# First version of the full recommender kernel: on-device edge sort, three propagation layers, language-model branch and batch scoring, in raw Bass with hand-written semaphores

A Trainium2 kernel in raw Bass, reviewed for correctness before it was run.

## The reference

~~~python
import numpy as np
import jax
import jax.numpy as jnp
def _softmax(x, axis=-1):
    return jax.nn.softmax(x, axis=axis)
def _gelu(x):
    return jax.nn.gelu(x, approximate=True)
def _silu(x):
    return jax.nn.silu(x)
def _sigmoid(x):
    return jax.nn.sigmoid(x)
def _layernorm(x, axis=-1, eps=1e-05):
    m = jnp.mean(x, axis=axis, keepdims=True)
    v = jnp.var(x, axis=axis, keepdims=True)
    return (x - m) / jnp.sqrt(v + eps)
def _scatter_add(tgt, idx, src, axis=0):
    return tgt.at[idx].add(src)
def _segment_sum(src, seg, n):
    return jax.ops.segment_sum(src, seg, n)
kernel_name = 'mk_rec_standalone_d1_rec_r8_c1280c'
def setup_inputs(seed: int=0):
    np.random.seed(seed)
    _w = jnp.asarray
    def _rec_inputs():
        import jax
        import jax.numpy as jnp
        _rk = jax.random.key(seed)
        r_users = jax.random.randint(jax.random.fold_in(_rk, 1), (1024,), 72, 99964, jnp.int32)
        r_items = jax.random.randint(jax.random.fold_in(_rk, 2), (1024,), 69, 199973, jnp.int32)
        return (r_users, r_items)
    r_users, r_items = _rec_inputs()
    def _L0_rec_setup():
        import jax, jax.numpy as jnp
        import numpy as np
        N_USERS = 12500
        N_ITEMS = 25000
        N_NODES = N_USERS + N_ITEMS
        NNZ = 375000
        DIM = 64
        LM_DIM = 64
        M_PHI = 1000
        N_LAYERS = 3
        SELECTED_K = 1000
        BATCH = 1024
        def _l2norm(x, eps=1e-12):
            return x / jnp.maximum(jnp.linalg.norm(x, axis=1, keepdims=True), eps)
        def _spmm(rows, cols, vals, x):
            return jax.ops.segment_sum(vals[:, None] * x[cols], rows, num_segments=N_NODES)
        key = jax.random.key(seed)
        ks = jax.random.split(key, 12)
        users = jax.random.randint(ks[0], (BATCH,), 0, N_USERS, dtype=jnp.int32)
        items = jax.random.randint(ks[1], (BATCH,), 0, N_ITEMS, dtype=jnp.int32)
        user_emb = 0.1 * jax.random.normal(ks[2], (N_USERS, DIM), jnp.float32)
        item_emb = 0.1 * jax.random.normal(ks[3], (N_ITEMS, DIM), jnp.float32)
        rows = jax.random.randint(ks[4], (NNZ,), 0, N_NODES, dtype=jnp.int32)
        cols = jax.random.randint(ks[5], (NNZ,), 0, N_NODES, dtype=jnp.int32)
        vals = jax.random.uniform(ks[6], (NNZ,), jnp.float32) * 0.1
        phi3 = jax.random.normal(ks[7], (N_USERS, DIM), jnp.float32) * 0.05
        phi4 = jax.random.normal(ks[8], (DIM, M_PHI), jnp.float32) * 0.05
        phi2 = jax.random.normal(ks[9], (N_USERS, M_PHI), jnp.float32) * 0.05
        user_lm_T = _l2norm(jax.random.normal(ks[10], (M_PHI, LM_DIM), jnp.float32))
        item_lm = _l2norm(jax.random.normal(ks[11], (N_ITEMS, LM_DIM), jnp.float32))
        return {'users': users, 'items': items, 'user_emb': user_emb, 'item_emb': item_emb, 'rows': rows, 'cols': cols, 'vals': vals, 'phi3': phi3, 'phi4': phi4, 'phi2': phi2, 'user_lm_T': user_lm_T, 'item_lm': item_lm}
    _L0_rec_all = _L0_rec_setup()
    _L0_rec_in = {k: v for k, v in _L0_rec_all.items() if k in ('user_emb', 'item_emb', 'rows', 'cols', 'vals', 'phi3', 'phi4', 'phi2', 'user_lm_T', 'item_lm')}
    del _L0_rec_all
    return {'r_users': r_users, 'r_items': r_items, 'L0_rec_user_emb': _L0_rec_in['user_emb'], 'L0_rec_item_emb': _L0_rec_in['item_emb'], 'L0_rec_rows': _L0_rec_in['rows'], 'L0_rec_cols': _L0_rec_in['cols'], 'L0_rec_vals': _L0_rec_in['vals'], 'L0_rec_phi3': _L0_rec_in['phi3'], 'L0_rec_phi4': _L0_rec_in['phi4'], 'L0_rec_phi2': _L0_rec_in['phi2'], 'L0_rec_user_lm_T': _L0_rec_in['user_lm_T'], 'L0_rec_item_lm': _L0_rec_in['item_lm']}
def reference(r_users, r_items, L0_rec_user_emb, L0_rec_item_emb, L0_rec_rows, L0_rec_cols, L0_rec_vals, L0_rec_phi3, L0_rec_phi4, L0_rec_phi2, L0_rec_user_lm_T, L0_rec_item_lm):
    import jax
    import jax.numpy as jnp
    def _L0_rec_ref(users, items, user_emb, item_emb, rows, cols, vals, phi3, phi4, phi2, user_lm_T, item_lm):
        import jax, jax.numpy as jnp
        import numpy as np
        N_USERS = 12500
        N_ITEMS = 25000
        N_NODES = N_USERS + N_ITEMS
        NNZ = 375000
        DIM = 64
        LM_DIM = 64
        M_PHI = 1000
        N_LAYERS = 3
        SELECTED_K = 1000
        BATCH = 1024
        def _l2norm(x, eps=1e-12):
            return x / jnp.maximum(jnp.linalg.norm(x, axis=1, keepdims=True), eps)
        def _spmm(rows, cols, vals, x):
            return jax.ops.segment_sum(vals[:, None] * x[cols], rows, num_segments=N_NODES)
        all_emb = jnp.concatenate([user_emb, item_emb], axis=0)
        acc = all_emb
        e = all_emb
        for _ in range(N_LAYERS):
            e = _spmm(rows, cols, vals, e)
            acc = acc + e
        light_out = acc / (N_LAYERS + 1)
        users_id_emb = light_out[:N_USERS]
        items_id_emb = light_out[N_USERS:]
        k = SELECTED_K
        phi1 = phi3 @ phi4
        ulm_t = user_lm_T[:k]
        user_lm = 0.1 * (phi1[:, :k] @ ulm_t) + 0.9 * (phi2[:, :k] @ ulm_t)
        gamma_id = jnp.sum(users_id_emb[users] * items_id_emb[items], axis=1)
        gamma_lm = jnp.sum(user_lm[users] * item_lm[items], axis=1)
        return 0.5 * gamma_id + gamma_lm
    y = _L0_rec_ref(r_users, r_items, L0_rec_user_emb, L0_rec_item_emb, L0_rec_rows, L0_rec_cols, L0_rec_vals, L0_rec_phi3, L0_rec_phi4, L0_rec_phi2, L0_rec_user_lm_T, L0_rec_item_lm)
    return y
_drawn_inputs = setup_inputs
def setup_inputs(seed=0):
    import zlib
    import numpy as np
    out = dict(_drawn_inputs(seed))
    spreads = {}
    factors = {'L0_rec_user_emb': 5.663,
     'L0_rec_item_emb': 4.475,
     'L0_rec_vals': 8.0,
     'L0_rec_phi3': 3.19,
     'L0_rec_phi4': 5.081}
    for name, (base, spread) in spreads.items():
        noise = np.random.default_rng([zlib.crc32(name.encode()), seed]).standard_normal(out[name].shape)
        drawn = base * np.exp(spread * noise) if base else spread * noise
        out[name] = jnp.asarray(drawn.astype(out[name].dtype))
    for name, factor in factors.items():
        out[name] = (out[name] * factor).astype(out[name].dtype)
    return out
~~~

## The kernel

A first version; none has passed the check yet.

The kernel counting-sorts 375,000 edges by destination block of 128 nodes. It builds one-hot histograms on the PE, keeps running ranks in PSUM across five streams, and scatters three-word records (row within block, value, table index) to DRAM. Each of the three layers then gathers source rows per 128-edge chunk, multiplies them by a value-weighted selector matrix, and adds the product to the SBUF accumulator at an offset read from a chunk map. The language-model score is computed for the 1024 batch users only, and the final dot products combine gathered rows of all four tables.

~~~python
import numpy as np
import concourse.bass as bass
from concourse import mybir
from contextlib import ExitStack
def rec_kernel(nc, r_users, r_items, user_emb, item_emb, rows, cols, vals, phi3, phi4, phi2, user_lm_T,
               item_lm, out):
    f32, f16, i32 = mybir.dt.float32, mybir.dt.float16, mybir.dt.int32
    ALU = mybir.AluOpType
    ACT = mybir.ActivationFunctionType
    AX = mybir.AxisListType
    P = 128
    N_USERS, DIM = user_emb.shape
    N_ITEMS = item_emb.shape[0]
    N_NODES = N_USERS + N_ITEMS
    NNZ = rows.shape[0]
    BATCH = r_users.shape[0]
    M_PHI = phi2.shape[1]
    LAYERS = 3
    BLOCKS = -(-N_NODES // P)
    BUCKETS = BLOCKS + 1
    STREAMS = 5
    FULL = NNZ // P
    TAIL = NNZ - FULL * P
    SCOLS = -(-(FULL + 1) // (2 * STREAMS)) * 2
    COLS = SCOLS * STREAMS
    SBODIES = SCOLS // 2
    HALF = 8
    CHUNKS = -(-((COLS * P + BUCKETS * (P - 1)) // P) // (2 * HALF)) * 2 * HALF
    BODIES = CHUNKS // (2 * HALF)
    MAPCOLS = -(-CHUNKS // P)
    GROUPS = BATCH // P
    KT = 8
    CREDIT = 1
    KS = M_PHI // KT
    tables = [nc.dram_tensor(f"table{l}", (P * BUCKETS, DIM), f32, kind="Internal").ap() for l in range(LAYERS + 1)]
    sorted_dram = nc.dram_tensor("sorted_edges", (P * CHUNKS, 3), f32, kind="Internal").ap()
    map_dram = nc.dram_tensor("chunk_map", (MAPCOLS * P,), i32, kind="Internal").ap()
    ctx = ExitStack()
    with ctx:
        def sb(name, shape, dt=f32):
            return ctx.enter_context(nc.sbuf_tensor(name, shape, dt))
        def pb(name, shape, dt=f32):
            return ctx.enter_context(nc.psum_tensor(name, shape, dt))
        def sem(name):
            return ctx.enter_context(nc.semaphore(name))
        acc = sb("acc", [P, BUCKETS * DIM])
        raw_rows = acc[:, 0:COLS].bitcast(i32)
        raw_cols = acc[:, COLS:2 * COLS].bitcast(i32)
        raw_vals = acc[:, 2 * COLS:3 * COLS]
        scratch_i = acc[:, 3 * COLS:4 * COLS].bitcast(i32)
        hi = acc[:, 4 * COLS:5 * COLS]
        rec = sb("rec", [P, COLS, 3])
        rec_s = rec[:, :, :].rearrange("p (s c) f -> p s c f", s=STREAMS)
        srt = sb("srt", [P, CHUNKS, 3])
        phi2_g = srt[:, :, :].rearrange("p c f -> p (c f)")[:, 0:GROUPS * M_PHI].rearrange("p (g m) -> p g m", g=GROUPS)
        free_words = [0]
        def late(shape):
            width = int(np.prod(shape[1:]))
            at = free_words[0]
            free_words[0] += width
            assert free_words[0] <= COLS * 3
            flat = rec[:, :, :].rearrange("p c f -> p (c f)")[0:shape[0], at:at + width]
            if len(shape) == 2:
                return flat
            names = "abc"[:len(shape) - 1]
            return flat.rearrange(f"p ({' '.join(names)}) -> p {' '.join(names)}", **dict(zip(names, shape[1:])))
        iota_i = sb("iota_i", [P, BUCKETS], i32)
        iota_b = sb("iota_b", [P, BUCKETS], f16)
        iota_r = sb("iota_r", [P, P])
        tmap_i = sb("tmap_i", [P, MAPCOLS], i32)
        tmap = sb("tmap", [P, MAPCOLS])
        ident = sb("ident", [P, P])
        ones = sb("ones", [P, P], f16)
        below = sb("below", [P, P], f16)
        rest = sb("rest", [P, P], f16)
        onehot = sb("onehot", [P, 2, STREAMS, BUCKETS], f16)
        picked = sb("picked", [P, BUCKETS])
        pos = sb("pos", [P, 2, STREAMS])
        pos_i = sb("pos_i", [P, 2, STREAMS], i32)
        pos_lo = sb("pos_lo", [P, 2, STREAMS], i32)
        pos_hi = sb("pos_hi", [P, 2, STREAMS], i32)
        pos_out = sb("pos_out", [P, 2, STREAMS], i32)
        rec_out = sb("rec_out", [P, 2, STREAMS, 3])
        base = sb("base", [P, STREAMS + 1, BUCKETS])
        cnt = sb("cnt", [P, BUCKETS])
        cnt_i = sb("cnt_i", [P, BUCKETS], i32)
        nch_i = sb("nch_i", [P, BUCKETS], i32)
        nch = sb("nch", [P, BUCKETS])
        ends = sb("ends", [P, BUCKETS])
        zero_b = sb("zero_b", [P, BUCKETS])
        blk = sb("blk", [P, MAPCOLS])
        blk_i = sb("blk_i", [P, MAPCOLS], i32)
        chunk_map = sb("chunk_map_sb", [1, MAPCOLS * P], i32)
        idx = sb("idx", [P, 2, HALF], i32)
        got = late([P, 2, HALF, DIM])
        sel = late([P, 2, HALF, P])
        r_i = sb("r_i", [P, 2, GROUPS], i32)
        r_f = sb("r_f", [P, 2, GROUPS])
        r_neg = sb("r_neg", [P, 2, GROUPS])
        r_c = sb("r_c", [P, 2, GROUPS])
        r_idx = sb("r_idx", [P, 2, GROUPS], i32)
        n_i = sb("n_i", [P, 2, GROUPS], i32)
        n_lo = sb("n_lo", [P, 2, GROUPS], i32)
        n_hi = sb("n_hi", [P, 2, GROUPS], i32)
        t_idx = sb("t_idx", [P, 2, GROUPS], i32)
        phi3_g = sb("phi3_g", [P, GROUPS, DIM])
        ilm_g = sb("ilm_g", [P, GROUPS, DIM])
        phi4_sb = sb("phi4_sb", [DIM, M_PHI])
        ulm = sb("ulm", [KS, KT, DIM])
        phi4T = late([KS, KT, DIM])
        w1 = late([DIM, DIM])
        ulm9 = late([KS, KT, DIM])
        featT = late([P, KT + 1, P])
        user_lm = late([P, GROUPS, DIM])
        gamma_lm = sb("gamma_lm", [P, GROUPS])
        gamma_id = sb("gamma_id", [P, GROUPS])
        result = sb("result", [P, GROUPS])
        light = late([P, 2 * GROUPS, DIM])
        banks = [pb(f"bank{i}", [P, 512]) for i in range(8)]
        count = [banks[s][:, 0:BUCKETS] for s in range(STREAMS)]
        s_load = sem("s_load")
        s_tab0 = sem("s_tab0")
        s_batch = sem("s_batch")
        s_lmw = sem("s_lmw")
        s_const = sem("s_const")
        s_vconst = sem("s_vconst")
        s_tail = sem("s_tail")
        s_prep = sem("s_prep")
        s_ridx = sem("s_ridx")
        s_lmg = sem("s_lmg")
        s_hoh = [sem(f"s_hoh{h}") for h in range(2)]
        s_hused = [sem(f"s_hused{h}") for h in range(2)]
        s_zsrt = sem("s_zsrt")
        s_base = sem("s_base")
        s_roh = [sem(f"s_roh{h}") for h in range(2)]
        s_rank = [sem(f"s_rank{h}") for h in range(2)]
        s_read = [sem(f"s_read{h}") for h in range(2)]
        s_rused = [sem(f"s_rused{h}") for h in range(2)]
        s_recs = [sem(f"s_recs{h}") for h in range(2)]
        s_pos = [sem(f"s_pos{h}") for h in range(2)]
        s_pc = sem("s_pc")
        s_scat = [sem(f"s_scat{h}") for h in range(2)]
        s_mapo = sem("s_mapo")
        s_map = sem("s_map")
        s_srt = sem("s_srt")
        s_idx = [[sem(f"s_idx{l}{h}") for h in range(2)] for l in range(LAYERS)]
        s_got = [[sem(f"s_got{l}{h}") for h in range(2)] for l in range(LAYERS)]
        s_sel = [[sem(f"s_sel{l}{h}") for h in range(2)] for l in range(LAYERS)]
        s_prod = [[sem(f"s_prod{l}{h}") for h in range(2)] for l in range(LAYERS)]
        s_free = [[sem(f"s_free{l}{h}") for h in range(2)] for l in range(LAYERS)]
        s_zacc = sem("s_zacc")
        s_add = sem("s_add")
        s_tab = sem("s_tab")
        s_fin = sem("s_fin")
        s_light = sem("s_light")
        s_ft = sem("s_ft")
        s_ftc = sem("s_ftc")
        s_lm = sem("s_lm")
        s_lmc = sem("s_lmc")
        s_out = sem("s_out")
        block = ctx.enter_context(nc.Block())
        U0 = N_USERS // P
        UR = N_USERS - U0 * P
        I0 = P - UR
        IB = (N_ITEMS - I0) // P
        IR = N_ITEMS - I0 - IB * P
        @block.sync
        def _(sp):
            sp.wait_ge(s_tail, 3)
            for raw, dram in ((raw_rows, rows), (raw_cols, cols), (raw_vals, vals)):
                sp.dma_start(raw[:, 0:FULL], dram[0:FULL * P].rearrange("(p n) -> p n", p=P)).then_inc(s_load, 16)
                sp.dma_start(raw[0:TAIL, FULL:FULL + 1], dram[FULL * P:NNZ].rearrange("(p n) -> p n", n=1)).then_inc(s_load, 16)
            sp.dma_start(r_i[:, 0, :], r_users.rearrange("(p g) -> p g", g=GROUPS)).then_inc(s_batch, 16)
            sp.dma_start(r_i[:, 1, :], r_items.rearrange("(p g) -> p g", g=GROUPS)).then_inc(s_batch, 16)
            sp.dma_start(phi4_sb[:, :], phi4).then_inc(s_lmw, 16)
            sp.dma_start(ulm[:, :, :], user_lm_T.rearrange("(c k) d -> k c d", k=KS)).then_inc(s_lmw, 16)
            sp.wait_ge(s_vconst, 1)
            sp.dma_start(sorted_dram.rearrange("(p c) f -> p (c f)", p=P),
                         srt[:, :, :].rearrange("p c f -> p (c f)")).then_inc(s_zsrt, 16)
            t0 = tables[0].rearrange("(p b) d -> p b d", p=P)
            sp.dma_start(t0[:, 0:U0, :], user_emb[0:U0 * P, :].rearrange("(b p) d -> p b d", p=P)).then_inc(s_tab0, 16)
            sp.dma_start(t0[0:UR, U0, :], user_emb[U0 * P:N_USERS, :]).then_inc(s_tab0, 16)
            sp.dma_start(t0[UR:P, U0, :], item_emb[0:I0, :]).then_inc(s_tab0, 16)
            sp.dma_start(t0[:, U0 + 1:U0 + 1 + IB, :], item_emb[I0:I0 + IB * P, :].rearrange("(b p) d -> p b d", p=P)).then_inc(s_tab0, 16)
            sp.dma_start(t0[0:IR, U0 + 1 + IB, :], item_emb[I0 + IB * P:N_ITEMS, :]).then_inc(s_tab0, 16)
            sp.wait_ge(s_mapo, 1)
            sp.dma_start(map_dram.rearrange("(p j) -> p j", p=P), blk_i[:, :]).then_inc(s_map, 16)
            sp.wait_ge(s_map, 16)
            sp.dma_start(chunk_map[0:1, :], map_dram.rearrange("(a n) -> a n", a=1)).then_inc(s_map, 16)
            for h in range(2):
                sp.wait_ge(s_scat[h], 16 * STREAMS * SBODIES)
            sp.dma_start(srt[:, :, :].rearrange("p c f -> p (c f)"),
                         sorted_dram.rearrange("(p c) f -> p (c f)", p=P)).then_inc(s_srt, 16)
            for l in range(LAYERS):
                sp.wait_ge(s_add, CREDIT + CHUNKS * (l + 1))
                sp.dma_start(tables[l + 1].rearrange("(p b) d -> p (b d)", p=P), acc[:, :]).then_inc(s_tab, 16)
            sp.wait_ge(s_fin, 1)
            sp.dma_start(out.rearrange("(p g) -> p g", g=GROUPS), result[:, :]).then_inc(s_out, 16)
            sp.wait_ge(s_out, 16)
        @block.gpsimd
        def _(pool):
            pool.iota(iota_i[:, :], pattern=[[1, BUCKETS]], base=0, channel_multiplier=0).then_inc(s_const, 1)
            pool.iota(tmap_i[:, :], pattern=[[1, MAPCOLS]], base=0, channel_multiplier=MAPCOLS).then_inc(s_const, 1)
            pool.memset(ones[:, :], 1.0).then_inc(s_const, 1)
            pool.memset(ident[:, :], 0.0).then_inc(s_const, 1)
            pool.wait_ge(s_const, 4)
            pool.affine_select(out=ident[:, :], in_=ident[:, :], compare_op=ALU.not_equal, fill=1.0,
                               base=0, pattern=[[-1, P]], channel_multiplier=1).then_inc(s_const, 1)
            pool.affine_select(out=below[:, :], in_=ones[:, :], compare_op=ALU.is_gt, fill=0.0,
                               base=0, pattern=[[1, P]], channel_multiplier=-1).then_inc(s_const, 1)
            pool.affine_select(out=rest[:, :], in_=ones[:, :], compare_op=ALU.is_ge, fill=0.0,
                               base=0, pattern=[[-1, P]], channel_multiplier=1).then_inc(s_const, 1)
            pool.wait_ge(s_ridx, 1)
            for g in range(GROUPS):
                for dst, src, side in ((phi3_g[:, g, :], phi3, 0), (ilm_g[:, g, :], item_lm, 1)):
                    pool.indirect_dma_start(dst, None, src, bass.IndirectOffsetOnAxis(r_idx[:, side, g:g + 1], 0))\
                        .then_inc(s_lmg, 16)
            pool.wait_ge(s_zsrt, 16)
            with pool.Fori(0, SBODIES) as i:
                for h in range(2):
                    pool.wait_ge(s_recs[h], i + 1)
                    pool.wait_ge(s_pos[h], i + 1)
                    pool.nop(nofuse=True)
                    for s in range(STREAMS):
                        pool.indirect_dma_start(sorted_dram, bass.IndirectOffsetOnAxis(pos_out[:, h, s:s + 1], 0),
                                                rec_out[:, h, s, :], None).then_inc(s_scat[h], 16)
            pool.wait_ge(s_tab0, 80)
            for l in range(LAYERS):
                if l:
                    pool.wait_ge(s_tab, 16 * l)
                with pool.Fori(0, BODIES) as k:
                    for h in range(2):
                        pool.wait_ge(s_idx[l][h], k + 1)
                        pool.nop(nofuse=True)
                        for j in range(HALF):
                            pool.indirect_dma_start(got[:, h, j, :], None, tables[l],
                                                    bass.IndirectOffsetOnAxis(idx[:, h, j:j + 1], 0))\
                                .then_inc(s_got[l][h], 16)
            pool.wait_ge(s_add, CREDIT + CHUNKS * LAYERS)
            for g in range(GROUPS):
                pool.indirect_dma_start(phi2_g[:, g, :], None, phi2,
                                        bass.IndirectOffsetOnAxis(r_idx[:, 0, g:g + 1], 0)).then_inc(s_lmg, 16)
            pool.wait_ge(s_tab, 16 * LAYERS)
            for l in range(LAYERS + 1):
                for side in range(2):
                    for g in range(GROUPS):
                        pool.indirect_dma_start(acc[:, ((l * 2 + side) * GROUPS + g) * DIM:((l * 2 + side) * GROUPS + g + 1) * DIM],
                                                None, tables[l],
                                                bass.IndirectOffsetOnAxis(t_idx[:, side, g:g + 1], 0)).then_inc(s_light, 16)
        @block.scalar
        def _(act):
            act.wait_ge(s_prep, 8)
            def stage_records(i, h, first):
                if not first:
                    act.wait_ge(s_scat[h], i * (16 * STREAMS))
                act.activation(rec_out[:, h, :, :], rec_s[:, :, bass.ds(i * 2 + h, 1), :].rearrange("p s c f -> p s (c f)"), ACT.Copy)\
                   .then_inc(s_recs[h], 1)
            for h in range(2):
                stage_records(0, h, True)
            with act.Fori(1, SBODIES) as i:
                for h in range(2):
                    stage_records(i, h, False)
            act.wait_ge(s_srt, 16)
            for l in range(LAYERS):
                with act.Fori(0, BODIES) as k:
                    for h in range(2):
                        act.wait_ge(s_prod[l][h], k + 1)
                        act.activation(idx[:, h, :], srt[:, bass.ds(k * (2 * HALF) + h * HALF, HALF), 2:3].rearrange("p c f -> p (c f)"), ACT.Copy)\
                           .then_inc(s_idx[l][h], 1)
        @block.tensor
        def _(pe):
            pe.wait_ge(s_const, 7)
            def histogram(i, h, first):
                pe.wait_ge(s_hoh[h], i + 1)
                for s in range(STREAMS):
                    last = pe.matmul(count[s], ones[:, :], onehot[:, h, s, :], start=first, stop=False, skip_group_check=True)
                last.then_inc(s_hused[h], 1)
            histogram(0, 0, True)
            histogram(0, 1, False)
            with pe.Fori(1, SBODIES) as i:
                for h in range(2):
                    histogram(i, h, False)
            pe.wait_ge(s_base, 1)
            for s in range(STREAMS):
                pe.matmul(count[s], ident[:, :], base[:, s, :], start=True, stop=False, skip_group_check=True)
            with pe.Fori(0, SBODIES) as i:
                for h in range(2):
                    pe.wait_ge(s_roh[h], i + 1)
                    for s in range(STREAMS):
                        pe.matmul(count[s], below[:, :], onehot[:, h, s, :], start=False, stop=False, skip_group_check=True)\
                          .then_inc(s_rank[h], 1)
                    for s in range(STREAMS):
                        pe.wait_ge(s_read[h], i * STREAMS + s + 1)
                        last = pe.matmul(count[s], rest[:, :], onehot[:, h, s, :], start=False, stop=False, skip_group_check=True)
                    last.then_inc(s_rused[h], 1)
            for l in range(LAYERS):
                for h in range(2):
                    pe.sem_inc(s_prod[l][h], 1)
                with pe.Fori(0, BODIES) as k:
                    for h in range(2):
                        pe.wait_ge(s_sel[l][h], k + 1)
                        pe.wait_ge(s_free[l][h], k + 1)
                        pe.wait_ge(s_got[l][h], k * (16 * HALF) + 16 * HALF)
                        for j in range(HALF):
                            last = pe.matmul(banks[h][:, j * DIM:(j + 1) * DIM], sel[:, h, j, :], got[:, h, j, :], start=True, stop=True)
                        last.then_inc(s_prod[l][h], 1)
            pe.wait_ge(s_lmw, 32)
            for c in range(KT):
                last = pe.transpose(banks[2][0:KS, c * DIM:(c + 1) * DIM], phi4_sb[:, c * KS:(c + 1) * KS], ident[0:DIM, 0:DIM])
            last.then_inc(s_lm, 1)
            pe.wait_ge(s_lmc, 1)
            for c in range(KT):
                last = pe.matmul(banks[3][0:DIM, 0:DIM], phi4T[:, c, :], ulm[:, c, :], start=(c == 0), stop=(c == KT - 1))
            last.then_inc(s_lm, 1)
            pe.wait_ge(s_lmg, 16 * 3 * GROUPS)
            pe.wait_ge(s_lmc, 3)
            for g in range(GROUPS):
                if g:
                    pe.wait_ge(s_ftc, g)
                for c in range(4):
                    pe.transpose(banks[4][0:KS, c * P:(c + 1) * P], phi2_g[:, g, c * KS:(c + 1) * KS], ident[:, :])
                for c in range(4):
                    pe.transpose(banks[5][0:KS, c * P:(c + 1) * P], phi2_g[:, g, (c + 4) * KS:(c + 5) * KS], ident[:, :])
                pe.transpose(banks[6][0:DIM, 0:P], phi3_g[:, g, :], ident[:, :]).then_inc(s_ft, 1)
                pe.wait_ge(s_ftc, g + 1)
                for c in range(KT):
                    pe.matmul(banks[7][:, g * DIM:(g + 1) * DIM], featT[0:KS, c, :], ulm9[:, c, :], start=(c == 0), stop=False, skip_group_check=True)
                pe.matmul(banks[7][:, g * DIM:(g + 1) * DIM], featT[0:DIM, KT, :], w1[:, :], start=False, stop=True, skip_group_check=True)\
                  .then_inc(s_lm, 1)
        @block.vector
        def _(dve):
            steps = [0]
            def step(ins):
                steps[0] += 1
                ins.then_inc(s_prep, 1)
                dve.wait_ge(s_prep, steps[0])
            dve.memset(raw_rows[:, FULL:COLS], BLOCKS * P).then_inc(s_tail, 1)
            dve.memset(raw_cols[:, FULL:COLS], 0).then_inc(s_tail, 1)
            dve.memset(raw_vals[:, FULL:COLS], 0.0).then_inc(s_tail, 1)
            dve.memset(srt[:, :, :], 0.0).then_inc(s_vconst, 1)
            dve.memset(zero_b[:, :], 0.0).then_inc(s_vconst, 1)
            dve.wait_ge(s_batch, 32)
            mark = sem("s_rchain")
            n = [0]
            def rstep(ins):
                n[0] += 1
                ins.then_inc(mark, 1)
                dve.wait_ge(mark, n[0])
            for side, size in ((0, N_USERS), (1, N_ITEMS)):
                rstep(dve.tensor_copy(r_f[:, side, :], r_i[:, side, :]))
                rstep(dve.tensor_scalar(r_neg[:, side, :], r_f[:, side, :], 0.0, float(size), ALU.is_lt, ALU.mult))
                rstep(dve.tensor_tensor(r_c[:, side, :], r_f[:, side, :], r_neg[:, side, :], ALU.add))
                rstep(dve.tensor_scalar(r_f[:, side, :], r_c[:, side, :], 0.0, float(size - 1), ALU.max, ALU.min))
                rstep(dve.tensor_copy(r_idx[:, side, :], r_f[:, side, :]))
                rstep(dve.tensor_scalar(n_i[:, side, :], r_f[:, side, :], float(N_USERS * side), None, ALU.add))
            rstep(dve.tensor_scalar(n_lo[:, :, :], n_i[:, :, :], P - 1, None, ALU.bitwise_and))
            rstep(dve.tensor_scalar(n_hi[:, :, :], n_i[:, :, :], 7, None, ALU.arith_shift_right))
            rstep(dve.scalar_tensor_tensor(t_idx[:, :, :], n_lo[:, :, :], float(BUCKETS), n_hi[:, :, :], ALU.mult, ALU.add))
            dve.sem_inc(s_ridx, 1)
            dve.wait_ge(s_const, 7)
            step(dve.tensor_copy(iota_b[:, :], iota_i[:, :]))
            step(dve.tensor_copy(iota_r[:, :], iota_i[:, 0:P]))
            step(dve.tensor_copy(tmap[:, :], tmap_i[:, :]))
            dve.wait_ge(s_load, 96)
            step(dve.tensor_scalar(scratch_i, raw_rows, 7, None, ALU.arith_shift_right))
            step(dve.tensor_copy(hi, scratch_i))
            def one_hots(i, h, into):
                for s in range(STREAMS):
                    last = dve.tensor_scalar(onehot[:, h, s, :], iota_b[:, :], hi[:, bass.ds(i * 2 + (h + s * SCOLS), 1)], None, ALU.is_equal)
                last.then_inc(into[h], 1)
            for h in range(2):
                one_hots(0, h, s_hoh)
            with dve.Fori(1, SBODIES) as i:
                for h in range(2):
                    dve.wait_ge(s_hused[h], i)
                    one_hots(i, h, s_hoh)
            step(dve.tensor_scalar(scratch_i, raw_rows, P - 1, None, ALU.bitwise_and))
            step(dve.tensor_copy(rec[:, :, 0], scratch_i))
            step(dve.tensor_scalar(scratch_i, raw_cols, P - 1, None, ALU.bitwise_and))
            step(dve.tensor_scalar(raw_rows, raw_cols, 7, None, ALU.arith_shift_right))
            step(dve.scalar_tensor_tensor(rec[:, :, 2], scratch_i, float(BUCKETS), raw_rows, ALU.mult, ALU.add))
            step(dve.tensor_copy(rec[:, :, 1], raw_vals))
            assert steps[0] >= 8
            for h in range(2):
                dve.wait_ge(s_hused[h], SBODIES)
            step(dve.tensor_copy(base[:, 1, :], count[0]))
            for s in range(1, STREAMS):
                step(dve.tensor_tensor(base[:, s + 1, :], base[:, s, :], count[s], ALU.add))
            step(dve.tensor_scalar(cnt_i[:, :], base[:, STREAMS, :], float(P - 1), None, ALU.add))
            step(dve.tensor_scalar(nch_i[:, :], cnt_i[:, :], 7, None, ALU.arith_shift_right))
            step(dve.tensor_copy(nch[:, :], nch_i[:, :]))
            step(dve.tensor_tensor_scan(ends[:, :], nch[:, :], zero_b[:, :], 0.0, ALU.add, ALU.add))
            step(dve.tensor_tensor(cnt[:, :], ends[:, :], nch[:, :], ALU.subtract))
            step(dve.tensor_scalar(base[:, 0, :], cnt[:, :], float(P), None, ALU.mult))
            for s in range(1, STREAMS):
                step(dve.tensor_tensor(base[:, s, :], base[:, s, :], base[:, 0, :], ALU.add))
            dve.sem_inc(s_base, 1)
            for j in range(MAPCOLS):
                step(dve.tensor_scalar(picked[:, :], ends[:, :], tmap[:, j:j + 1], 0.0, ALU.is_le, ALU.add, accum_out=blk[:, j:j + 1]))
            step(dve.tensor_scalar(blk_i[:, :], blk[:, :], float(BUCKETS - 1), float(DIM), ALU.min, ALU.mult))
            dve.sem_inc(s_mapo, 1)
            pchain = [0]
            def places(i, h, first, nth):
                for s in range(STREAMS):
                    dve.wait_ge(s_rank[h], i * STREAMS + s + 1)
                    dve.scalar_tensor_tensor(picked[:, :], iota_b[:, :], hi[:, bass.ds(i * 2 + (h + s * SCOLS), 1)], count[s],
                                             ALU.is_equal, ALU.mult, accum_out=pos[:, h, s:s + 1]).then_inc(s_read[h], 1)
                dve.wait_ge(s_read[h], i * STREAMS + STREAMS)
                dve.tensor_copy(pos_i[:, h, :], pos[:, h, :]).then_inc(s_pc, 1)
                dve.wait_ge(s_pc, nth * 3 + 1)
                dve.tensor_scalar(pos_lo[:, h, :], pos_i[:, h, :], P - 1, None, ALU.bitwise_and).then_inc(s_pc, 1)
                dve.tensor_scalar(pos_hi[:, h, :], pos_i[:, h, :], 7, None, ALU.arith_shift_right).then_inc(s_pc, 1)
                dve.wait_ge(s_pc, nth * 3 + 3)
                if not first:
                    dve.wait_ge(s_scat[h], i * (16 * STREAMS))
                dve.scalar_tensor_tensor(pos_out[:, h, :], pos_lo[:, h, :], float(CHUNKS), pos_hi[:, h, :], ALU.mult, ALU.add)\
                   .then_inc(s_pos[h], 1)
            one_hots(0, 0, s_roh)
            one_hots(0, 1, s_roh)
            places(0, 0, True, 0)
            dve.wait_ge(s_rused[0], 1)
            one_hots(1, 0, s_roh)
            places(0, 1, True, 1)
            dve.wait_ge(s_rused[1], 1)
            one_hots(1, 1, s_roh)
            places(1, 0, False, 2)
            with dve.Fori(2, SBODIES) as i:
                dve.wait_ge(s_rused[0], i)
                one_hots(i, 0, s_roh)
                places(i - 1, 1, False, i * 2 - 1)
                dve.wait_ge(s_rused[1], i)
                one_hots(i, 1, s_roh)
                places(i, 0, False, i * 2)
            places(SBODIES - 1, 1, False, 2 * SBODIES - 1)
            def selectors(l, k, h):
                dve.wait_ge(s_prod[l][h], k + 1)
                for j in range(HALF):
                    c = bass.ds(k * (2 * HALF) + (h * HALF + j), 1)
                    last = dve.tensor_scalar(sel[:, h, j, :], iota_r[:, :], srt[:, c, 0], srt[:, c, 1], ALU.is_equal, ALU.mult)
                last.then_inc(s_sel[l][h], 1)
            def add_products(l, k, h):
                _, at = nc.values_load_multi_w_load_instructions(
                    chunk_map[0:1, bass.ds(k * (2 * HALF) + h * HALF, HALF)], engines=[mybir.EngineType.DVE],
                    min_val=0, max_val=(BUCKETS - 1) * DIM)
                dve.wait_ge(s_prod[l][h], k + 2)
                for j in range(HALF):
                    dst = acc[:, bass.ds(at[j], DIM)]
                    dve.wait_ge(s_add, k * (2 * HALF) + (l * CHUNKS + h * HALF + j + CREDIT))
                    last = dve.tensor_tensor(dst, dst, banks[h][:, j * DIM:(j + 1) * DIM], ALU.add).then_inc(s_add, 1)
                dve.wait_ge(s_add, k * (2 * HALF) + (l * CHUNKS + h * HALF + HALF + CREDIT))
                dve.sem_inc(s_free[l][h], 1)
            dve.wait_ge(s_srt, 16)
            dve.wait_ge(s_map, 32)
            for l in range(LAYERS):
                if l:
                    dve.wait_ge(s_tab, 16 * l)
                dve.memset(acc[:, :], 0.0).then_inc(s_zacc, 1)
                for h in range(2):
                    dve.sem_inc(s_free[l][h], 1)
                dve.wait_ge(s_zacc, l + 1)
                if l == 0:
                    dve.sem_inc(s_add, CREDIT)
                selectors(l, 0, 0)
                with dve.Fori(0, BODIES - 1) as k:
                    selectors(l, k, 1)
                    add_products(l, k, 0)
                    selectors(l, k + 1, 0)
                    add_products(l, k, 1)
                selectors(l, BODIES - 1, 1)
                add_products(l, BODIES - 1, 0)
                add_products(l, BODIES - 1, 1)
            dve.wait_ge(s_lm, 1)
            dve.tensor_copy(phi4T[:, :, :].rearrange("k c d -> k (c d)"), banks[2][0:KS, :]).then_inc(s_lmc, 1)
            dve.wait_ge(s_lm, 2)
            dve.tensor_scalar(w1[:, :], banks[3][0:DIM, 0:DIM], 0.1, None, ALU.mult).then_inc(s_lmc, 1)
            dve.tensor_scalar(ulm9[:, :, :], ulm[:, :, :], 0.9, None, ALU.mult).then_inc(s_lmc, 1)
            for g in range(GROUPS):
                if g:
                    dve.wait_ge(s_lm, 2 + g)
                dve.wait_ge(s_ft, g + 1)
                dve.tensor_copy(featT[0:KS, 0:4, :].rearrange("k c u -> k (c u)"), banks[4][0:KS, :])
                dve.tensor_copy(featT[0:KS, 4:8, :].rearrange("k c u -> k (c u)"), banks[5][0:KS, :])
                dve.tensor_copy(featT[0:DIM, KT, :], banks[6][0:DIM, 0:P]).then_inc(s_ftc, 1)
            dve.wait_ge(s_lm, 2 + GROUPS)
            dve.tensor_tensor(user_lm[:, :, :].rearrange("p g d -> p (g d)"), banks[7][:, :],
                              ilm_g[:, :, :].rearrange("p g d -> p (g d)"), ALU.mult).then_inc(s_lmc, 1)
            dve.wait_ge(s_lmc, 4)
            dve.tensor_reduce(gamma_lm[:, :], user_lm[:, :, :], AX.X, ALU.add).then_inc(s_lmc, 1)
            dve.wait_ge(s_light, 16 * 2 * GROUPS * (LAYERS + 1))
            rows_of = acc[:, 0:(LAYERS + 1) * 2 * GROUPS * DIM].rearrange("p (l n) -> p n l", l=LAYERS + 1)
            dve.tensor_reduce(light[:, :, :].rearrange("p n d -> p (n d)"), rows_of, AX.X, ALU.add).then_inc(s_lmc, 1)
            dve.wait_ge(s_lmc, 6)
            dve.tensor_tensor(user_lm[:, :, :], light[:, 0:GROUPS, :], light[:, GROUPS:2 * GROUPS, :], ALU.mult).then_inc(s_lmc, 1)
            dve.wait_ge(s_lmc, 7)
            dve.tensor_reduce(gamma_id[:, :], user_lm[:, :, :], AX.X, ALU.add).then_inc(s_lmc, 1)
            dve.wait_ge(s_lmc, 8)
            dve.scalar_tensor_tensor(result[:, :], gamma_id[:, :], 0.5 / (LAYERS + 1) ** 2, gamma_lm[:, :], ALU.mult, ALU.add)\
               .then_inc(s_fin, 1)
_INS = ['r_users', 'r_items', 'L0_rec_user_emb', 'L0_rec_item_emb', 'L0_rec_rows', 'L0_rec_cols', 'L0_rec_vals',
        'L0_rec_phi3', 'L0_rec_phi4', 'L0_rec_phi2', 'L0_rec_user_lm_T', 'L0_rec_item_lm']
def kernel(**inputs):
    import numpy as _np
    import concourse.bacc as _bacc
    from concourse import mybir as _mybir
    from concourse.bass_utils import run_bass_kernel_spmd as _run
    nc = _bacc.Bacc("TRN2", target_bir_lowering=False, num_devices=1)
    arrays, args = {}, []
    for name in _INS:
        a = _np.ascontiguousarray(inputs[name])
        arrays[f"in_{name}"] = a
        args.append(nc.dram_tensor(f"in_{name}", a.shape, _mybir.dt.from_np(a.dtype), kind="ExternalInput").ap())
    batch = arrays["in_r_users"].shape[0]
    out = nc.dram_tensor("out_scores", (batch,), _mybir.dt.float32, kind="ExternalOutput").ap()
    rec_kernel(nc, *args, out)
    r = _run(nc, [arrays], core_ids=[0])
    return r.results[0]["out_scores"]
~~~

## The check

The check is the build for the chip, then a run in the instruction-level simulator with its race detector on. The run must end, and the outputs must be finite and agree with the reference within bounds. The ways it can end:

A. it passes
B. a data race: two accesses to the same memory (SBUF, PSUM or DRAM) that nothing orders, a PSUM bank conflict among them
C. a semaphore race: a wait that different increments can meet, or an increment or clear that is not ordered with a wait and can change what the wait sees
D. deadlock or hang: instructions wait on each other for ever, whether the build finds the cycle, the simulator stops, or the run times out
E. NaN or inf turns up in an output or on the way
F. wrong values: finite, but they differ from the reference by more than the check allows
G. a read of memory that was never written or still holds another tile's data, or an access out of bounds
H. the build refuses the kernel: no space, an operand or instruction that the hardware rules do not allow, or a check of the builder such as low-precision accumulation
I. the chip stops the program with an error

## The review, before the run

**Sizes.** BUCKETS=294, COLS=2930, SCOLS=586, SBODIES=293, CHUNKS=3232, BODIES=202, MAPCOLS=26. SBUF comes to about 195 KiB per partition, under the roughly 208 KiB usable. The `late` tensors take 6848 of 8790 words. All eight PSUM banks are allocated, one tensor each.

**Least trusted place: ACT's entry wait against DVE's `step` chain.** ACT starts with `act.wait_ge(s_prep, 8)` and at once runs `stage_records(0, h, True)`, which has no other wait. That copy reads all three fields of `rec`. Counting `step` calls in DVE order:
- 1–3: `iota_b`, `iota_r`, `tmap`
- 4–5: `scratch_i`, `hi`
- 6: `scratch_i` from the rows
- 7: `rec[:, :, 0]`
- 8: `scratch_i` from the columns
- 9: `raw_rows` becomes the column block
- 10: `rec[:, :, 2]`
- 11: `rec[:, :, 1]`

The value 8 is reached when only field 0 exists. The wait would have to be 11. `assert steps[0] >= 8` holds with 11 steps, so it protects nothing.

Step 9 runs over 2930 elements per partition, while ACT's copy has only 15. ACT therefore reads fields 1 and 2 of stream columns 0 and 1 before steps 10 and 11 write them. Nothing orders that read with those DVE writes. Later bodies wait on `s_scat`, which depends on `s_pos`, and DVE reaches that after step 11. The fault is thus confined to the two staged first bodies.

The unordered pair is ACT's read of `rec` against DVE's step 10 write. The bytes read are also unwritten and hold NaN, so a NaN or uninitialised-read report could come first.

**Checked and found safe**
- Raw loads: `sp.wait_ge(s_tail, 3)` orders the pad memsets before the DMAs. Six DMAs give 96, which DVE awaits.
- Zero fill of `sorted_dram`: `s_vconst` precedes it, and Pool waits `s_zsrt` before scattering.
- Histogram: `s_hoh`/`s_hused` alternate per half. Only `histogram(0, 0, True)` starts the group, and DVE reads after both halves reach 293.
- Rank: `below` matmuls signal `s_rank`, and `rest` matmuls wait `i * STREAMS + s + 1` on `s_read`. PE and DVE are never in one bank together.
- `s_pc`: `nth` runs 0, 1, 2, then `2i-1` and `2i`, ending at `2*SBODIES-1`. Three increments per call match.
- `pos_out` and `rec_out` reuse waits for `80*i` on `s_scat[h]`. SP's final wait of 23,440 equals 80×293.
- Layer loop: the initial `s_prod` and `s_free` credits match `k+1` and `k+2`. `got`, `sel`, `idx` and the product banks are each freed before reuse, and no wait cycle appears.
- `s_add`: the credit plus one per add serialises all adds. SP waits `1+3232*(l+1)`, and DVE waits `s_tab` before clearing `acc`.
- Aliases: `phi2_g` overwrites `srt` after the last add, and the final gathers into `acc` follow `s_tab` 48.
- PSUM: `banks[7]` restarts per group. The Trainium skill's "PSUM — Partial Sum Buffer" says a start clears written-bits, not data, so finished groups survive.
- Table index `(n%128)*294 + n//128` agrees between loads, records and `t_idx`. Unwritten `tables[0]` rows are never gathered.
- Indices above the table size are clipped, as the reference's gather does. Scores scale by 0.5/16. Counts and positions stay below 2^24 and `iota_b` is exact in fp16.

**Residual doubt.** `picked` is rewritten by consecutive DVE instructions without a wait, which relies on in-order writes. The accumulate semantics of `accum_out` and the dynamic register loads cannot be confirmed from the text.

Chances: A 2%, B 62%, C 3%, D 2%, E 14%, F 3%, G 9%, H 4%, I 1%.

Forecast: B

## The result

The version read memory that it had not written, or went out of bounds.

~~~text
RuntimeError: Attempt to read data for sbuf tensor rec (id: 7) accessed memory that's partially uninitialized
~~~

## The repair

A later version passed the same check. Against the failing version:

~~~diff
--- before.py
+++ after.py
@@ -126,6 +126,7 @@
         s_vconst = sem("s_vconst")
         s_tail = sem("s_tail")
         s_prep = sem("s_prep")
+        s_records = sem("s_records")
         s_ridx = sem("s_ridx")
         s_lmg = sem("s_lmg")
         s_hoh = [sem(f"s_hoh{h}") for h in range(2)]
@@ -249,7 +250,7 @@
                                                 bass.IndirectOffsetOnAxis(t_idx[:, side, g:g + 1], 0)).then_inc(s_light, 16)
         @block.scalar
         def _(act):
-            act.wait_ge(s_prep, 8)
+            act.wait_ge(s_records, 1)
             def stage_records(i, h, first):
                 if not first:
                     act.wait_ge(s_scat[h], i * (16 * STREAMS))
@@ -380,7 +381,7 @@
             step(dve.tensor_scalar(raw_rows, raw_cols, 7, None, ALU.arith_shift_right))
             step(dve.scalar_tensor_tensor(rec[:, :, 2], scratch_i, float(BUCKETS), raw_rows, ALU.mult, ALU.add))
             step(dve.tensor_copy(rec[:, :, 1], raw_vals))
-            assert steps[0] >= 8
+            dve.sem_inc(s_records, 1)
             for h in range(2):
                 dve.wait_ge(s_hused[h], SBODIES)
             step(dve.tensor_copy(base[:, 1, :], count[0]))
@@ -403,6 +404,8 @@
             def places(i, h, first, nth):
                 for s in range(STREAMS):
                     dve.wait_ge(s_rank[h], i * STREAMS + s + 1)
+                    if s:
+                        dve.wait_ge(s_read[h], i * STREAMS + s)
                     dve.scalar_tensor_tensor(picked[:, :], iota_b[:, :], hi[:, bass.ds(i * 2 + (h + s * SCOLS), 1)], count[s],
                                              ALU.is_equal, ALU.mult, accum_out=pos[:, h, s:s + 1]).then_inc(s_read[h], 1)
                 dve.wait_ge(s_read[h], i * STREAMS + STREAMS)
~~~

## Which parts matter

Each of these was run through the same check:

- only the part of the repair at lines 129 to 129 (from `s_ridx = sem("s_ridx")`) of the failing version: read memory that it had not written, or went out of bounds, as before
- only the part of the repair at lines 406 to 406 (from `dve.scalar_tensor_tensor(picked[:, :], iota_b[:, :], hi[:, bass.ds(i *`) of the failing version: read memory that it had not written, or went out of bounds, as before
- the repair without its part at lines 252 to 252 (from `act.wait_ge(s_prep, 8)`) of the failing version: read memory that it had not written, or went out of bounds, as before
- the repair without its part at lines 383 to 383 (from `assert steps[0] >= 8`) of the failing version: deadlocked ("DeadlockException: Deadlock detected! / simulate(): machine quiescent with 18 timeline(s) still parked — deadlock: /   core 0 I-1443: parked on SemWait { wait: SyncWait { sync_type: semaphore, id: 130, ant_name: Some("s_scat0"), wait_mode: sem_ge_imm, wait_value: Some(80), wait_reg: None }, receive_overhead_ns: 7 }")
- the repair without its part at lines 406 to 406 (from `dve.scalar_tensor_tensor(picked[:, :], iota_b[:, :], hi[:, bass.ds(i *`) of the failing version: failed with a data race ("RaceCondition: Single-core race (core 0) / WRITE(picked) without proper synchronization with prior op WRITE(picked) which is DVE instruction #3014, but this WRITE is only synchronized with DVE instructions through #3008. / Prior Instruction I-1370 : DVE TensorScalarPtr wait:S[s_rank0]>=1 out=[dt.float32@picked_set:[[294, 128], [1, 294]], dt.float32@pos_set:[[10, 128], [1, 1]]] in=[dt.float16@iota_b_set:[[294, 128], [1, 294]], dt.float32@acc_set+11720:[[18816, 128], [1, 1]], dt.float32@bank0_set:[[512, 128], [1, 294]]] op0=AluOpType.is_equal reverse0=Fals")

## Why

**The fault.** `rec` is built on VectorE by a chain of `step(...)` calls, each adding one to `s_prep` and waiting for it. ScalarE starts on `act.wait_ge(s_prep, 8)` and then runs `stage_records(0, h, True)` for both halves, with no other wait. That copy reads all three fields of `rec`.

Counting steps in VectorE order:
- 1 to 3 are `iota_b`, `iota_r` and `tmap`.
- 4 and 5 are `scratch_i` and `hi`.
- 6 is `scratch_i` from the rows.
- 7 is `rec[:, :, 0]`.
- 8 is `scratch_i` from the columns.
- 9 overwrites `raw_rows`.
- 10 is `rec[:, :, 2]`.
- 11 is `rec[:, :, 1]`.

At the value 8 only field 0 exists. Step 10 cannot start until step 9, over 2930 elements per partition, has finished. ScalarE's copy covers 15 elements per partition, so it reads fields 1 and 2 while nothing has yet written them. This matches "sbuf tensor rec (id: 7) accessed memory that's partially uninitialized": one field in three was there. `assert steps[0] >= 8` holds with 11 steps and so checked nothing useful.

**What cures it.** The repair adds `s_records`. VectorE runs `dve.sem_inc(s_records, 1)` after step 11, whose own wait has already seen step 11 complete, and ScalarE waits `act.wait_ge(s_records, 1)`. This orders the writes of all three record fields of `rec` before the first read, so it is a cure and does not just silence the check.

The runs agree:
- With the old ScalarE wait put back and all else repaired, the uninitialised read returns.
- With only the declaration of `s_records`, or only the `picked` wait, it fails as before.
- Without the increment the kernel deadlocks. ScalarE stands at the first line of its program on `s_records`, which nothing raises. Pool, in its first scatter body, waits for `s_recs[0]` from ScalarE. VectorE, further on in its own program, reaches `places(1, 0, False, 2)` and waits there for `s_scat[0]` at 80, the wait the message prints. This is a missing increment, not a cycle of waits.

By the count, waiting for `s_prep` at 11 would also do (not run).

**A second fault behind it.** In `places`, the five `scalar_tensor_tensor` calls all write `picked`, and the only wait between them, on `s_rank[h]`, does not wait for the previous write. The repair adds `dve.wait_ge(s_read[h], i * STREAMS + s)` for `s` above 0. Without it the check reports a race of WRITE(picked) with a prior WRITE(picked). The printed prior write has `s_rank0` at 1, `bank0` and offset 11720 = 4 × 2930, which is stream 0 of `places(0, 0, True, 0)`. This has nothing to do with the first message, but the kernel does not pass without it.

**Not settled.** The first message names neither the engine nor the instruction. That it is ScalarE's copy follows from the count and from the run with the old wait.

## On a chip

Yes: by the code, the first two columns of each of five streams, 10 × 128 = 1280 real edges, can carry whatever SBUF held as value and table index, giving wrong sums and gathers at stray rows. The Trainium skill's page "Trainium Architecture — The Big Picture" says engines run in parallel and are ordered only by semaphores, so nothing on the chip would make ScalarE wait for steps 10 and 11. The second fault, on `picked`, looks harmless there, since no line reads `picked` back; that rests on the code alone.

## The review in hindsight

The review named the cause exactly: it counted the eleven steps, found that 8 falls after field 0 only, and saw that the `assert` protects nothing. It then chose B at 62% and gave G 9%.

The step that went wrong is putting a race report first, on the strength of "The unordered pair is ACT's read of `rec` against DVE's step 10 write." The pair is unordered, but the review had already shown that ScalarE reads before step 10 can begin. At that moment there is no earlier write to race with, only bytes never written, and the simulator checks those at the read itself. The next sentence, "a NaN or uninitialised-read report could come first", was the right conclusion, left as an aside.

There is a second flaw. It wrote that `picked` "relies on in-order writes" and left it as residual doubt. In the repair without the `picked` wait, the check reports such a pair as a race. The code gave a hint: elsewhere VectorE waits on a semaphore between writes of one scratch tensor, as the chunk-map loop does by wrapping each write of `picked` in `step`.

## What to carry to other kernels

When one engine waits for a count on a shared progress semaphore, number every increment in the producer's order and check that the last write the consumer needs lies at or below that count; an assert on the total does not show this. A semaphore raised once, after waits have seen every needed write complete, avoids the count. If the early read is a copy out of an SBUF tensor, as ScalarE's is here, and comes before any write to those bytes, expect an uninitialised-read report ahead of a race report. Here a scratch output rewritten by consecutive VectorE instructions also needed a wait on the previous write to pass the race detector, even though nothing reads it.
